# A change to a kernel

A Trainium2 kernel in Tile. Each change is traced through the code before it is run; then its result is given, and at the end why.

## The inputs

From the reference program:

~~~python
kernel_name = 'mk_seq_preln_d1_jaxref_r8_1b1e2f'
_drawn_inputs = setup_inputs
def setup_inputs(seed: int=0):
    np.random.seed(seed)
    _w = jnp.asarray
    def _L0_attn_setup():
        import jax, jax.numpy as jnp
        import numpy as np
        B, T, D = (2, 256, 128)
        H = 16
        HD = D // H
        key = jax.random.key(seed)
        ks = jax.random.split(key, 6)
        s = D ** (-0.5)
        x = jax.random.normal(ks[0], (B, T, D), dtype=jnp.float32)
        Wq = jax.random.normal(ks[1], (D, D), dtype=jnp.float32) * s
        Wk = jax.random.normal(ks[2], (D, D), dtype=jnp.float32) * s
        Wv = jax.random.normal(ks[3], (D, D), dtype=jnp.float32) * s
        Wo = jax.random.normal(ks[4], (D, D), dtype=jnp.float32) * s
        bo = jnp.zeros((D,), dtype=jnp.float32)
        return {'x': x, 'Wq': Wq, 'Wk': Wk, 'Wv': Wv, 'Wo': Wo, 'bo': bo}
    _L0_attn_in = _L0_attn_setup()
    def _L0_ffn_setup():
        import jax, jax.numpy as jnp
        import numpy as np
        TEMPERATURE = 1.0
        TOPK = 2
        key = jax.random.key(seed)
        ks = jax.random.split(key, 6)
        S, B, H, F, E = (256, 4, 128, 512, 8)
        x = jax.random.normal(ks[0], (S, B, H), dtype=jnp.float32)
        gate_w = jax.random.normal(ks[1], (E, H), dtype=jnp.float32) * (1.0 / np.sqrt(H))
        w1 = jax.random.normal(ks[2], (E, H, F), dtype=jnp.float32) * (1.0 / np.sqrt(H))
        b1 = jnp.zeros((E, F), dtype=jnp.float32)
        w2 = jax.random.normal(ks[3], (E, F, H), dtype=jnp.float32) * (1.0 / np.sqrt(F))
        b2 = jnp.zeros((E, H), dtype=jnp.float32)
        return {'x': x, 'gate_w': gate_w, 'w1': w1, 'b1': b1, 'w2': w2, 'b2': b2}
    _L0_ffn_in = _L0_ffn_setup()
    _d = {'L0_attn_x': _L0_attn_in['x'], 'L0_attn_Wq': _L0_attn_in['Wq'], 'L0_attn_Wk': _L0_attn_in['Wk'], 'L0_attn_Wv': _L0_attn_in['Wv'], 'L0_attn_Wo': _L0_attn_in['Wo'], 'L0_attn_bo': _L0_attn_in['bo'], 'L0_ffn_gate_w': _L0_ffn_in['gate_w'], 'L0_ffn_w1': _L0_ffn_in['w1'], 'L0_ffn_b1': _L0_ffn_in['b1'], 'L0_ffn_w2': _L0_ffn_in['w2'], 'L0_ffn_b2': _L0_ffn_in['b2']}
    _x0 = _d['L0_attn_x']
    _d['L0_attn_x'] = jax.random.normal(jax.random.fold_in(jax.random.key(seed), 1), (8, 512, 128), dtype=_x0.dtype)
    del _x0
    return _d
def setup_inputs(seed=0):
    import zlib
    import numpy as np
    out = dict(_drawn_inputs(seed))
    spreads = {'L0_attn_bo': (0.0, 0.1), 'L0_ffn_b1': (0.0, 0.274), 'L0_ffn_b2': (0.0, 0.1)}
    factors = {}
    for name, (base, spread) in spreads.items():
        noise = np.random.default_rng([zlib.crc32(name.encode()), seed]).standard_normal(out[name].shape)
        drawn = base * np.exp(spread * noise) if base else spread * noise
        out[name] = jnp.asarray(drawn.astype(out[name].dtype))
    for name, factor in factors.items():
        out[name] = (out[name] * factor).astype(out[name].dtype)
    return out
~~~

## The kernel

This version passes the check below. Parts that the changes do not touch are left out, as marked.

~~~python
from contextlib import ExitStack
import concourse.bass as bass
import concourse.tile as tile
from concourse import mybir
from concourse.bass import ts
from concourse.masks import make_identity, make_causal_mask
from concourse._compat import with_exitstack
F32 = mybir.dt.float32
I32 = mybir.dt.int32
BF16 = mybir.dt.bfloat16
AF = mybir.ActivationFunctionType
ALU = mybir.AluOpType
AX = mybir.AxisListType
PSUM = bass.MemoryType.PSUM
DRAM = bass.MemoryType.DRAM
P = 128
# ... lines 17 to 19 left out
def preln_attn_moe(ctx: ExitStack, tc: tile.TileContext, x, wq, wk, wv, wo, bo,
                   gate_w, w1, b1, w2, b2, out):
    nc = tc.nc
    V = nc.vector
    B, T, D = x.shape
    E, _, F = w1.shape
    H, HD = 16, 8
    NT = T // P
    G, HG = 4, 4
    NP = H // 2
    FC = F // P
    SCALE = HD ** -0.5
# ... lines 32 to 38 stand in the diff
        (((0, 1, 0), (1, 1, 2 * P)),),
    )
    T_UNITS = (
        (((0, 0, 0),), ((1, 0, 0),)),
# ... lines 43 to 55 stand in the diff
    dram = ctx.enter_context(tc.tile_pool(name="dram", bufs=2, space=DRAM))
    slots = ctx.enter_context(tc.tile_pool(name="slots", bufs=1, space=DRAM))
    ps_sc = ctx.enter_context(tc.tile_pool(name="ps_sc", bufs=4, space=PSUM))
    ps_mm = ctx.enter_context(tc.tile_pool(name="ps_mm", bufs=3, space=PSUM))
    ps_o = ctx.enter_context(tc.tile_pool(name="ps_o", bufs=1, space=PSUM))
    def load_x(b):
        t = const.tile([P, NT, D], F32, tag=f"x{b}", name=f"x_{b}")
        nc.sync.dma_start(out=t, in_=x[b].rearrange("(c p) d -> p c d", p=P))
        return t
    xt = {0: load_x(0)}
    def load_w(w, name):
        t = const.tile([P, D], F32, tag=name, name=name)
# ... lines 68 to 73 left out
    xt[1] = load_x(1)
    ident = const.tile([P, P], F32, tag="ident", name="ident")
# ... lines 76 to 85 left out
    ones = const.tile([P, E], F32, tag="ones", name="ones")
# ... lines 87 to 90 left out
    ones_bf = const.tile([P, P], BF16, tag="onesbf", name="ones_bf")
    nc.gpsimd.memset(ones_bf, 1.0)
    empty = const.tile([P, XROW], F32, tag="empty", name="empty")
# ... lines 94 to 96 left out
    def packed_buffers(k):
        q2 = const.tile([P, H, T], BF16, tag=f"q2{k}", name=f"q2{k}")
        k2 = const.tile([P, H, T], BF16, tag=f"k2{k}", name=f"k2{k}")
        nc.sync.dma_start(out=k2[KS : KS + 2], in_=ones_bf)
        q2_buf.append(q2)
        k2_buf.append(k2)
        va = const.tile([P, NT, H, VC], F32, tag=f"va{k}", name=f"va{k}")
        nc.gpsimd.memset(va[:, :, :, HD:], 1.0)
        va_buf.append(va)
        pm = const.tile([P, HG, 4, 4], F32, tag=f"pm{k}", name=f"pm{k}")
        nc.gpsimd.memset(pm, NEG)
        pm_buf.append(pm)
    packed_buffers(0)
# ... lines 110 to 128 stand in the diff
        yield -0.5
        nc.gpsimd.memset(lower_bf, 1.0)
        nc.gpsimd.affine_select(
            out=lower_bf, in_=lower_bf, pattern=[[1, P]], compare_op=ALU.is_gt,
            fill=0.0, base=0, channel_multiplier=-1,
        )
        nc.gpsimd.iota(
# ... lines 136 to 142 stand in the diff
            )
        for e in range(E):
            nc.gpsimd.memset(rev[:, :, e : e + 1], float(E - e))
        gw_raw = const.tile([E, D], F32, tag="gwraw", name="gw_raw")
# ... lines 147 to 154 stand in the diff
            nc.tensor.transpose(pt[:, :n], src, ident[:n, :n])
            nc.vector.tensor_copy(
                dst if n == E else dst.rearrange("p e c -> p (e c)"), pt[:, :n]
# ... lines 158 to 174 stand in the diff
            pieces.append((
# ... lines 176 to 184 stand in the diff
                    empty.unsqueeze(1).to_broadcast([P, m, XROW]),
                ))
# ... lines 187 to 203 stand in the diff
        )
        for c in range(NT):
            nc.vector.tensor_scalar(
# ... lines 207 to 213 stand in the diff
        xnT = work.tile([P, T], F32, tag=f"xnT{name[0]}", name=f"xnT_{name}", bufs=1)
        nc.scalar.copy(xnT, pt)
        return xn, xnT
    packed, shifted, attended, added = set(), set(), set(), set()
    def project():
        by_fours = []
        for n, w in (("wq4", wq_sb), ("wk4", wk_sb)):
            w4 = const.tile([P, D], F32, tag=n, name=n)
            nc.scalar.copy(
                w4.rearrange("k (g d h) -> k g d h", g=G, h=HG),
                w.rearrange("k (g h d) -> k g d h", g=G, h=HG),
            )
            by_fours.append(w4)
        for b in range(B):
# ... lines 228 to 235 stand in the diff
                k_parts = slots.tile([G, 3, HD, HG, T], BF16, tag="kparts", name="kparts_0")
            else:
                q_parts = dram.tile([5, HD, H, T], BF16, tag="qparts", name=f"qparts_{b}")
                k_parts = dram.tile([3, HD, H, T], BF16, tag="kparts", name=f"kparts_{b}")
            part, rest, pq = {}, {}, {}
            def dense(s, w):
                pq[s] = mm_tile(f"pq_{b}_{s}")
                if b == 0:
                    w = by_fours[s]
                nc.tensor.matmul(pq[s], lhsT=w, rhs=xnT, start=True, stop=True)
                part[s] = work.tile([P, 3, T], BF16, tag="part", name=f"part_{b}_{s}")
                nc.scalar.copy(part[s][:, 0, :], pq[s])
            def first_rest(s):
                rest[s] = work.tile([P, T], F32, tag="rest", name=f"rest_{b}_{s}")
# ... lines 250 to 334 left out
        late = []
        def transposed(b, g, nh):
            pt = mm_tile(f"nmTp_{b}_{g}").bitcast(BF16)
            nc.tensor.transpose(
                pt[:32, :P], nh.rearrange("p l n u t -> p (l n u t)"), ident_bf
            )
            nmT = small.tile([32, P], BF16, tag="nmT", name=f"nmT_{b}_{g}")
            nc.scalar.copy(nmT, pt[:32, :P])
            late.append(lambda: rows(b, g, nmT))
        def rows(b, g, nmT):
            for l in range(2):
                (nc.scalar if b == 0 else nc.sync).dma_start(
                    out=q2_buf[b % 2][KS + l : KS + l + 1, HG * g : HG * g + HG],
                    in_=nmT[16 * l : 16 * l + 16],
                )
            shifted.add((b, g, 2))
# ... lines 351 to 408 left out
    def in_order(ins):
        for last in (selects[0], indirect[0]):
            if last is not None:
                tc.add_manual_dep(
# ... lines 413 to 419 left out
    def attend():
        products, late, on = [], [], {}
# ... lines 422 to 457 left out
                on[b] = work.tile([P, NT, D], F32, tag="on", name=f"on_{b}", bufs=1)
# ... lines 459 to 491 left out
        for b in range(B):
            for g in range(G):
# ... lines 494 to 496 left out
                for i, unit in enumerate(T_UNITS):
                    pts = []
                    for pr in range(2):
# ... lines 500 to 516 left out
                        for at in ((0,), (0, 3), (0,))[i]:
# ... lines 518 to 521 left out
                            selects[0] = nc.gpsimd.affine_select(
                                out=d, in_=d, pattern=[[0, 2], [1, P]],
                                compare_op=ALU.is_ge, fill=0.0, base=0,
                                channel_multiplier=-1,
                            )
                        pts.append(pt)
                        go_on()
                    products.append(lambda b=b, g=g, pts=pts, unit=unit, i=i: product(
                        b, g, pts, unit, i == 0, i == 2))
                attended.add((b, g))
        t = B
        while products or late:
            t += 0.5 / 24
            yield t
# ... lines 536 to 555 stand in the diff
                    pl[:, c * E : (c + 1) * E], lhsT=x2T[:, ts(c, P)], rhs=gwT,
                    start=True, stop=True,
                )
            def t8(tag, dtype=F32):
                return small.tile([P, NT, E], dtype, tag=tag, name=f"{tag}_{b}", bufs=1)
            def t1(tag):
                return small.tile([P, NT], F32, tag=tag, name=f"{tag}_{b}", bufs=1)
# ... lines 563 to 579 stand in the diff
            for k in range(2):
                m = gate[:, b, k, :]
# ... lines 582 to 590 stand in the diff
                    left = t8("left")
                    V.scalar_tensor_tensor(left, f, -2.0, pb, ALU.mult, ALU.add)
                yield soon()
            sel = t8("sel", BF16)
            V.tensor_tensor(
# ... lines 596 to 601 stand in the diff
            else:
                V.tensor_copy(before[:, 0, :], carry[b - 1])
            for c in range(NT):
# ... lines 605 to 612 stand in the diff
                start=True, stop=False,
            )
            nc.tensor.matmul(
                pr[:, : NT * E], lhsT=ones_bf,
# ... lines 617 to 792 stand in the diff
                tc.declare_no_dep(
# ... lines 794 to 891 stand in the diff
        def store(left):
            while len(done) > left:
                b, c, n = done.pop(0)
                nc.sync.dma_start(
                    out=out[b].rearrange("(c p) d -> p c d", p=P)[:, c : c + n],
                    in_=xt[b][:, c : c + n],
# ... lines 898 to 905 stand in the diff
                    "p (j c d) -> p j c d", j=2, c=NT
                )
# ... lines 908 to 914 stand in the diff
                    for other in tiled[k]:
                        tc.add_manual_dep(
                            ins.ins, other.name,
                            mybir.DependencyInfo(
                                mybir.DependencyClass.Sync, mybir.DependencyReason.DATA
                            ),
# ... lines 921 to 927 stand in the diff
                            xt[b][:, c, :], y[:, j, c, :], gate[:, b, j, c : c + 1],
# ... lines 929 to 939 stand in the diff
    }
    lanes = []
    with tc.manual_schedule(engines=ORDERED):
        for gen in (setup(), project(), shifts(), attend(), route(), experts(), sums()):
            lanes.append([next(gen), len(lanes), gen])
        while lanes:
            lane = min(lanes)
            try:
                lane[0] = max(lane[0], next(lane[2]))
            except StopIteration:
                lanes.remove(lane)
# ... lines 951 to 953 left out
def kernel(**inputs):
# ... lines 955 to 961 left out
    for name in _INS:
        a = _np.ascontiguousarray(inputs[name])
        arrays[f"in_{name}_dram"] = a
        args.append(nc.dram_tensor(f"in_{name}_dram", a.shape, _mybir.dt.from_np(a.dtype), kind="ExternalInput").ap())
    for i, (shape, dtype) in enumerate(_OUTS):
        dt = _mybir.dt.from_np(_np.dtype(dtype))
        args.append(nc.dram_tensor(f"out_{i}_dram", shape, dt, kind="ExternalOutput").ap())
# ... lines 969 to 972 left out
~~~

## The check

Each version is built for the chip and then run in the instruction-level simulator with its race detector on. The run must end, and the outputs must be finite and agree with the reference within bounds. A version can fail by a data race, a semaphore race, a deadlock, NaN or inf, wrong values, a read of memory that it has not written, or a refusal by the build. The simulator fills memory that was never written with NaN and refuses most reads of bytes that still belong to an earlier tile. Tile gives a tile its slot at its first write; tiles of one tag take their slots in the order in which the code first writes them, while other ready work may be reordered; a deadlock over slots is found when the kernel is built.

## Change 1, to the kernel above

~~~diff
--- before.py
+++ after.py
@@ -32,7 +32,7 @@
     KS = 72
     LEAD = 0.55
     WARM = 40
-    XB = 4
+    XB = 3
     S_UNITS = (
         (((0, 3, 0),), ((1, 3, 0),)),
         (((0, 0, 0), (0, 2, P)), ((1, 0, 0), (1, 2, P))),
@@ -43,13 +43,24 @@
         (((0, 1, 0), (0, 3, 3 * P)), ((1, 1, 0), (1, 3, 3 * P))),
         (((0, 2, 0), (1, 2, 2 * P)),),
     )
-    GROUPS = ((0, 1, 2, 3), (4, 5, 6), (7,))
+    GROUPS = ((0, 1, 2, 3, 4, 5, 6), (7,))
     def tiles_of(n):
         return (2 * n * T + E * (P - 1)) // P
-    MAXT = max(tiles_of(len(g)) for g in GROUPS)
-    WROW = F + FC
+    def sure_tiles(n):
+        return -(-(2 * n * T - E * (P - 1)) // P)
+    STEPS = []
+    for k, b in ((0, 1), (0, 3), (0, 5), (0, 6), (1, 7)):
+        n = GROUPS[k].index(b) + 1
+        last = n == len(GROUPS[k])
+        given = sum(m for j, _, m, _ in STEPS if j == k)
+        STEPS.append((k, b, tiles_of(n) - given if last else sure_tiles(n) // 4 * 4 - given, last))
+    MAXT = max(m for _, _, m, _ in STEPS)
+    WROW = F + FC + D
     XROW = D + 2
     NTOK = max(len(g) for g in GROUPS) * T
+    NEW = 2 * P if len(GROUPS[0]) == 1 else T + P
+    ROOM = (len(GROUPS[0]) * T + P, T)
+    SPARE = E - 1
     const = ctx.enter_context(tc.tile_pool(name="const", bufs=1))
     work = ctx.enter_context(tc.tile_pool(name="work", bufs=2))
     small = ctx.enter_context(tc.tile_pool(name="small", bufs=2))
@@ -110,19 +121,19 @@
     def mm_tile(name):
         return ps_mm.tile([P, T], F32, tag="mm", name=name)
     lower_bf = const.tile([P, P], BF16, tag="lowerbf", name="lower_bf")
-    number = const.tile([1, MAXT, E], F32, tag="number", name="number")
-    slot_no = const.tile([P, MAXT], F32, tag="slotno", name="slot_no")
+    number = const.tile([P, MAXT, E], F32, tag="number", name="number")
+    place_no = const.tile([P, MAXT], F32, tag="placeno", name="place_no")
+    room = [const.tile([P, E + 1], F32, tag=f"room{k}", name=f"room{k}") for k in range(2)]
     token = const.tile([P, NT], F32, tag="token", name="token")
     gwT = const.tile([P, E], F32, tag="gwT", name="gwT")
     b1T = const.tile([P, E, FC], F32, tag="b1T", name="b1T")
     wrows = slots.tile([E, P, WROW], F32, tag="wrows", name="wrows")
     w2_sb = const.tile([P, FC * E * D], F32, tag="w2", name="w2_sb")
-    b2_sb = const.tile([3, E * D], BF16, tag="b2", name="b2_sb")
     xs, ys = [], []
-    for k, g in enumerate(GROUPS):
-        n = tiles_of(len(g))
-        xs.append(slots.tile([n * P, XROW], F32, tag=f"xs{k}", name=f"xs{k}"))
-        ys.append(slots.tile([2 * NTOK + n * P, D], F32, tag=f"ys{k}", name=f"ys{k}"))
+    for k in range(2):
+        n = E * ROOM[k] + SPARE * P
+        xs.append(slots.tile([n, XROW], F32, tag=f"xs{k}", name=f"xs{k}"))
+        ys.append(slots.tile([2 * NTOK + MAXT * P, D], F32, tag=f"ys{k}", name=f"ys{k}"))
     def setup():
         yield -0.95
         packed_buffers(1)
@@ -136,7 +147,12 @@
             number, pattern=[[1, MAXT], [0, E]], base=0, channel_multiplier=0,
             allow_small_or_imprecise_dtypes=True,
         )
-        for t in (slot_no, token):
+        for k in range(2):
+            nc.gpsimd.iota(
+                room[k], pattern=[[ROOM[k], E + 1]], base=0, channel_multiplier=0,
+                allow_small_or_imprecise_dtypes=True,
+            )
+        for t in (place_no, token):
             nc.gpsimd.iota(
                 t, pattern=[[P, t.shape[1]]], base=0, channel_multiplier=1,
                 allow_small_or_imprecise_dtypes=True,
@@ -147,8 +163,6 @@
         nc.sync.dma_start(out=gw_raw, in_=gate_w)
         b1_raw = const.tile([E * FC, P], F32, tag="b1raw", name="b1_raw")
         nc.sync.dma_start(out=b1_raw, in_=b1.rearrange("e (c f) -> (e c) f", f=P))
-        b2_raw = const.tile([E, D], F32, tag="b2raw", name="b2_raw")
-        nc.sync.dma_start(out=b2_raw, in_=b2)
         yield 0.4
         for dst, src, n in ((gwT, gw_raw, E), (b1T, b1_raw, E * FC)):
             pt = mm_tile(f"setup_{dst.name}")
@@ -158,17 +172,11 @@
             )
         yield 0.5
         nc.sync.dma_start(
-            out=wrows[:, :, F:].rearrange("e p c -> p e c"), in_=b1T
+            out=wrows[:, :, F : F + FC].rearrange("e p c -> p e c"), in_=b1T
         )
-        left = b2_raw
-        for l in range(3):
-            part = const.tile([E, D], BF16, tag=f"b2p{l}", name=f"b2p{l}")
-            V.tensor_copy(part, left)
-            nc.sync.dma_start(out=b2_sb[l : l + 1], in_=part)
-            if l < 2:
-                rest = const.tile([E, D], F32, tag=f"b2r{l}", name=f"b2r{l}")
-                V.tensor_tensor(rest, left, part, ALU.subtract)
-                left = rest
+        nc.sync.dma_start(
+            out=wrows[:, :, F + FC :], in_=b2.unsqueeze(1).to_broadcast([E, P, D])
+        )
         pieces = []
         for e in range(E):
             pieces.append((wrows[e, :, 0:F], w1[e]))
@@ -176,9 +184,9 @@
                 w2_sb.rearrange("p (c e h) -> p c e h", c=FC, e=E)[:, :, e],
                 w2[e].rearrange("(c p) h -> p c h", p=P),
             ))
-        for k in range(len(GROUPS)):
+        for k, c0 in ((0, E * ROOM[0] // P), (1, 0)):
             n = xs[k].shape[0] // P
-            for c in range(0, n, 4):
+            for c in range(c0, n, 4):
                 m = min(4, n - c)
                 pieces.append((
                     xs[k].rearrange("(c p) d -> p c d", p=P)[:, c : c + m],
@@ -187,17 +195,18 @@
         for n, (dst, src) in enumerate(pieces):
             yield 0.6 + 0.085 * n
             nc.sync.dma_start(out=dst, in_=src)
-    def layernorm_T(src, name, t):
+    def layernorm_T(src, name, t, each):
         stats = small.tile([P, NT, 6], F32, tag="stats", name=f"stats_{name}")
         mv = small.tile([P, NT, 2], F32, tag="mv", name=f"mv_{name}")
         for c in range(NT):
             nc.vector.bn_stats(stats[:, c, :], src[:, c, :])
             nc.vector.bn_aggr(mv[:, c, :], stats[:, c, :])
+            yield t[0] + each * (c + 1)
         rstd = small.tile([P, NT], F32, tag="rstd", name=f"rstd_{name}")
         ve = small.tile([P, NT], F32, tag="ve", name=f"ve_{name}")
         nc.vector.tensor_scalar(ve, mv[:, :, 1], EPS, None, ALU.add)
         nc.gpsimd.tensor_tensor(rstd, ve, mhalf, ALU.pow)
-        yield t[0]
+        yield t[1]
         xn = work.tile(
             [P, NT, D if name[0] == "a" else XROW], F32, tag=f"xn{name[0]}", name=f"xn_{name}",
             bufs=1 if name[0] == "a" else XB,
@@ -207,7 +216,9 @@
                 xn[:, c, :D], src[:, c, :], mv[:, c, 0:1], rstd[:, c : c + 1],
                 ALU.subtract, ALU.mult,
             )
-        yield t[1]
+            if c < NT - 1:
+                yield t[1] + each * (c + 1)
+        yield t[2]
         pt = mm_tile(f"xnTp_{name}")
         for c in range(NT):
             nc.tensor.transpose(pt[:, ts(c, P)], xn[:, c, :D], ident)
@@ -228,8 +239,10 @@
             yield b - 1.8
             if 0 < b < B - 1:
                 xt[b + 1] = load_x(b + 1)
-            yield b - 1.60
-            _, xnT = yield from layernorm_T(xt[b], f"a{b}", (b - 1.49, b - 1.42))
+            yield b - 1.70
+            _, xnT = yield from layernorm_T(
+                xt[b], f"a{b}", (b - 1.70, b - 1.50, b - 1.41), 0.025
+            )
             yield b - 1.36
             if b == 0:
                 q_parts = slots.tile([G, 5, HD, HG, T], BF16, tag="qparts", name="qparts_0")
@@ -536,20 +549,23 @@
             go_on()
     gate = const.tile([P, B, 2, NT], F32, tag="gate", name="gate")
     pick = const.tile([P, B, 2, NT * E], F32, tag="pick", name="pick")
-    rank = const.tile([P, B, NT * E], F32, tag="rank", name="rank")
-    xn2, carry, slot, owner, begin, scatters = {}, {}, {}, {}, {}, {}
+    xn2, carry, slot, owner, begin = {}, {}, {}, {}, {}
+    row_no, slot_no, given = {}, {}, {}
+    scatters, gathers = {}, {0: [], 1: []}
     def route():
         for b in range(B):
             group = next(g for g in GROUPS if b in g)
-            now = [b + 1.24]
-            def soon(step=0.03 if b == B - 1 else 0.035):
-                now[0] += step
+            now = [b + (1.24 if b < B - 1 else 1.14)]
+            step = 0.012 if b >= B - 2 else 0.018
+            def soon(steps=1.0, step=step):
+                now[0] += steps * step
                 return now[0]
             yield now[0]
+            t = [soon(0), soon(7), soon(4)]
             xn2[b], x2T = yield from layernorm_T(
-                xt[b], f"f{b}", (soon(0.06 if b == B - 1 else 0.09), soon())
-            )
-            yield soon()
+                xt[b], f"f{b}", t, step / 2 if b == B - 1 else step
+            )
+            yield soon(1.5)
             pl = mm_tile(f"pl_{b}")
             for c in range(NT):
                 nc.tensor.matmul(
@@ -563,17 +579,19 @@
             def wide(a):
                 return a.unsqueeze(2).to_broadcast([P, NT, E])
             lg = pl[:, : NT * E].rearrange("p (c e) -> p c e", e=E)
+            yield soon(1.5)
             mx = t1("mx")
             V.tensor_reduce(mx, lg, AX.X, ALU.max)
             ls = t8("ls")
             V.tensor_tensor(ls, lg, wide(mx), ALU.subtract)
             ex = t8("ex")
             nc.scalar.activation(ex, ls, AF.Exp)
-            yield soon()
+            yield soon(1.5)
             sm = t1("sm")
             V.tensor_reduce(sm, ex, AX.X, ALU.add)
             rs = t1("rs")
             V.reciprocal(rs, sm)
+            yield soon()
             pb = t8("pb")
             V.tensor_tensor(pb, ex, wide(rs), ALU.mult)
             left = pb
@@ -582,9 +600,11 @@
                 V.tensor_reduce(m, left, AX.X, ALU.max)
                 eq = t8(f"eq{k}")
                 V.tensor_tensor(eq, left, wide(m), ALU.is_equal)
+                yield soon()
                 V.tensor_tensor(eq, eq, rev, ALU.mult)
                 km = t1(f"km{k}")
                 V.tensor_reduce(km, eq, AX.X, ALU.max)
+                yield soon()
                 f = pick[:, b, k, :].rearrange("p (c e) -> p c e", e=E)
                 V.tensor_tensor(f, eq, wide(km), ALU.is_equal)
                 if k == 0:
@@ -596,6 +616,7 @@
                 sel.rearrange("p c e -> p (c e)"), pick[:, b, 0, :], pick[:, b, 1, :],
                 ALU.add,
             )
+            yield soon()
             before = small.tile([P, NT + 1, E], BF16, tag="before", name=f"before_{b}")
             if b == group[0]:
                 V.memset(before[:, 0, :], 0.0)
@@ -605,8 +626,10 @@
                 V.tensor_tensor(
                     before[:, c + 1, :], before[:, c, :], sel[:, c, :], ALU.add
                 )
+                if c == 1:
+                    yield soon()
             carry[b] = before[:, NT, :]
-            yield soon()
+            yield soon(1.5)
             pr = mm_tile(f"pr_{b}")
             nc.tensor.matmul(
                 pr[:, : NT * E], lhsT=lower_bf, rhs=sel.rearrange("p c e -> p (c e)"),
@@ -617,176 +640,229 @@
                 rhs=before[:, 0:NT, :].rearrange("p c e -> p (c e)"), start=False,
                 stop=True,
             )
-            V.tensor_copy(rank[:, b, :], pr[:, : NT * E])
-            if b == group[-1]:
-                yield soon()
-                yield from dispatch(GROUPS.index(group), soon)
-    def dispatch(k, soon):
-        group = GROUPS[k]
-        b0, n = group[0], len(group)
-        nt = tiles_of(n)
-        pc = mm_tile(f"pc_{k}")
-        nc.tensor.matmul(
-            pc[:, :E], lhsT=ones_bf, rhs=carry[group[-1]], start=True, stop=True
+            yield soon(1.5)
+            k = GROUPS.index(group)
+            at = t8("at")
+            V.tensor_tensor(
+                at, pr[:, : NT * E].rearrange("p (c e) -> p c e", e=E),
+                room[k][:, :E].unsqueeze(1).to_broadcast([P, NT, E]), ALU.add,
+            )
+            mine = small.tile([P, 2, NT * E], F32, tag="mine", name=f"mine_{b}", bufs=1)
+            V.tensor_tensor(
+                mine, pick[:, b],
+                at.rearrange("p c e -> p (c e)").unsqueeze(1).to_broadcast([P, 2, NT * E]),
+                ALU.mult,
+            )
+            yield soon()
+            place = small.tile([P, 2 * NT], F32, tag="place", name=f"place_{b}", bufs=1)
+            V.tensor_reduce(
+                place, mine.rearrange("p j (c e) -> p (j c) e", e=E), AX.X, ALU.add
+            )
+            slot[b] = small.tile([P, 2 * NT], I32, tag="slot", name=f"slot_{b}", bufs=XB)
+            V.tensor_copy(slot[b], place)
+            yield soon()
+            V.tensor_copy(xn2[b][:, :, D], place[:, 0:NT])
+            V.tensor_scalar(
+                xn2[b][:, :, D + 1], token, float((b - group[0]) * T), None, ALU.add
+            )
+            yield soon()
+            lanes.append([now[0], 100 + b, scatter(k, b, now[0])])
+            for s, (_, after, _, _) in enumerate(STEPS):
+                if after == b:
+                    yield from dispatch(s, soon)
+    def dispatch(s, soon):
+        k, b, m, last = STEPS[s]
+        pc = mm_tile(f"pc_{s}")
+        nc.tensor.matmul(pc[:, :E], lhsT=ones_bf, rhs=carry[b], start=True, stop=True)
+        yield soon()
+        def row(tag, dtype=F32, n=E):
+            return small.tile([P, n], dtype, tag=tag, name=f"{tag}_{s}", bufs=1)
+        def kept(tag, shape, dtype):
+            return const.tile(shape, dtype, tag=f"{tag}{s}", name=f"{tag}_{s}")
+        have = row("have", I32)
+        V.tensor_scalar(have, pc[:, :E], float(P - 1 if last else 0), None, ALU.add)
+        V.tensor_scalar(have, have, 7, None, ALU.arith_shift_right)
+        free = row("free")
+        V.tensor_copy(free, have)
+        yield soon()
+        if k in given:
+            V.tensor_tensor(free, free, given[k], ALU.subtract)
+        ends = row("ends")
+        V.tensor_tensor_scan(ends, ones, free, 0.0, ALU.mult, ALU.add)
+        first = row("first")
+        V.tensor_tensor(first, ends, free, ALU.subtract)
+        yield soon()
+        begins = row("begins", n=E + 1)
+        if k in given:
+            V.tensor_tensor(begins[:, :E], given[k], first, ALU.subtract)
+            V.scalar_tensor_tensor(
+                begins[:, :E], begins[:, :E], float(P), room[k][:, :E], ALU.mult, ALU.add
+            )
+        else:
+            V.scalar_tensor_tensor(
+                begins[:, :E], first, -float(P), room[k][:, :E], ALU.mult, ALU.add
+            )
+        V.scalar_tensor_tensor(
+            begins[:, E:], ends[:, E - 1 :], -float(P), room[k][:, E:], ALU.mult, ALU.add
         )
-        def row(tag, dtype=F32):
-            return small.tile([P, E], dtype, tag=tag, name=f"{tag}_{k}", bufs=1)
-        up = row("up", I32)
-        V.tensor_scalar(up, pc[:, :E], float(P - 1), None, ALU.add)
-        V.tensor_scalar(up, up, 7, None, ALU.arith_shift_right)
-        tiles = row("tiles")
-        V.tensor_copy(tiles, up)
-        ends = row("ends")
-        V.tensor_tensor_scan(ends, ones, tiles, 0.0, ALU.mult, ALU.add)
-        first = row("first")
-        V.tensor_tensor(first, ends, tiles, ALU.subtract)
-        V.tensor_scalar(first, first, float(P), None, ALU.mult)
-        at = small.tile([P, n * NT, E], F32, tag="at", name=f"at_{k}", bufs=1)
+        steps = row("steps")
+        V.tensor_tensor(steps, begins[:, 1:], begins[:, :E], ALU.subtract)
+        yield soon()
+        past = small.tile([P, m, E], F32, tag="past", name=f"past_{s}", bufs=1)
         V.tensor_tensor(
-            at, rank[:, b0 : b0 + n, :].rearrange("p b (c e) -> p (b c) e", e=E),
-            first.unsqueeze(1).to_broadcast([P, n * NT, E]), ALU.add,
+            past, ends.unsqueeze(1).to_broadcast([P, m, E]), number[:, :m, :], ALU.is_le
         )
-        slot[k] = small.tile([P, 2, n * NT], I32, tag="slot", name=f"slot_{k}", bufs=len(GROUPS))
+        own = row("own", n=m)
+        V.tensor_reduce(own, past, AX.X, ALU.add)
         yield soon()
-        for j in range(2):
-            mine = small.tile(
-                [P, n * NT, E], F32, tag="mine", name=f"mine_{k}_{j}", bufs=1
-            )
-            V.tensor_tensor(
-                mine.rearrange("p (b c) e -> p b (c e)", b=n),
-                at.rearrange("p (b c) e -> p b (c e)", b=n),
-                pick[:, b0 : b0 + n, j, :], ALU.mult,
-            )
-            place = small.tile(
-                [P, n * NT], F32, tag="place", name=f"place_{k}_{j}", bufs=1
-            )
-            V.tensor_reduce(place, mine, AX.X, ALU.add)
-            V.tensor_copy(slot[k][:, j, :], place)
-            if j == 0:
-                for s, b in enumerate(group):
-                    V.tensor_copy(xn2[b][:, :, D], place[:, ts(s, NT)])
-                    V.tensor_scalar(xn2[b][:, :, D + 1], token, float(s * T), None, ALU.add)
+        owner[s] = kept("owner", [1, m], I32)
+        V.tensor_scalar(owner[s], own[0:1], float(E - 1), None, ALU.min)
+        begin[s] = kept("begin", [1, m], I32)
+        V.tensor_scalar(begin[s], own[0:1], float(E - 1), float(D), ALU.min, ALU.mult)
         yield soon()
-        past = small.tile([1, nt, E], F32, tag="past", name=f"past_{k}", bufs=1)
         V.tensor_tensor(
-            past, ends[0:1].unsqueeze(1).to_broadcast([1, nt, E]), number[:, :nt, :],
-            ALU.is_le,
+            past, past, steps.unsqueeze(1).to_broadcast([P, m, E]), ALU.mult
         )
-        own = small.tile([1, nt], F32, tag="own", name=f"own_{k}", bufs=1)
-        V.tensor_reduce(own, past, AX.X, ALU.add)
-        owner[k] = small.tile([1, nt], I32, tag="owner", name=f"owner_{k}", bufs=len(GROUPS))
-        V.tensor_scalar(owner[k], own, float(E - 1), None, ALU.min)
-        begin[k] = small.tile([1, nt], I32, tag="begin", name=f"begin_{k}", bufs=len(GROUPS))
-        V.tensor_scalar(begin[k], own, float(E - 1), float(D), ALU.min, ALU.mult)
-        t = soon((0.09, 0.044, 0.037)[k])
-        lanes.append([t, 100 + k, scatter(k, t)])
-    def scatter(k, t):
-        b0, n = GROUPS[k][0], len(GROUPS[k])
+        jump = row("jump", n=m)
+        V.tensor_reduce(jump, past, AX.X, ALU.add)
+        yield soon()
+        slot_no[s] = kept("slotno", [P, m], F32)
+        V.scalar_tensor_tensor(
+            slot_no[s], jump, begins[:, 0:1], place_no[:, :m], ALU.add, ALU.add
+        )
+        row_no[s] = kept("rowno", [1, m], I32)
+        V.tensor_copy(row_no[s], slot_no[s][0:1])
+        if not last:
+            yield soon()
+            taken = row("taken")
+            V.tensor_scalar(taken, first, -1.0, float(m), ALU.mult, ALU.add)
+            V.scalar_tensor_tensor(taken, taken, 0.0, free, ALU.max, ALU.min)
+            if k in given:
+                V.tensor_tensor(given[k], given[k], taken, ALU.add)
+            else:
+                given[k] = const.tile([P, E], F32, tag=f"given{k}", name=f"given_{k}")
+                V.tensor_copy(given[k], taken)
+        if len(GROUPS[k]) > 1 and b == GROUPS[k][-2]:
+            fill = small.tile([1, E], I32, tag="fill", name=f"fill_{s}", bufs=1)
+            V.tensor_tensor(fill, pc[0:1, :E], room[k][0:1, :E], ALU.add)
+            yield soon(3)
+            _, found = nc.values_load_multi_w_load_instructions(
+                fill, engines=[mybir.EngineType.SP],
+                min_val=0, max_val=E * ROOM[k] - NEW,
+                skip_runtime_bounds_check_because="an expert has room for all tokens",
+            )
+            for e in range(E):
+                nc.sync.dma_start(
+                    out=xs[k][bass.ds(found[e], NEW)].rearrange("(p a) d -> p a d", p=P),
+                    in_=empty.unsqueeze(1).to_broadcast([P, NEW // P, XROW]),
+                )
+    def scatter(k, b, t):
         sent = []
-        for i in range(n * NT):
-            if i > 0:
-                t += (0.09, 0.044, 0.037)[k]
-                yield t
+        for i in range(NT):
             for j in range(2):
                 ins = nc.gpsimd.indirect_dma_start(
                     out=xs[k],
                     out_offset=bass.IndirectOffsetOnAxis(
-                        ap=slot[k][:, j, i : i + 1], axis=0
+                        ap=slot[b][:, j * NT + i : j * NT + i + 1], axis=0
                     ),
-                    in_=xn2[b0 + i // NT][:, i % NT, :], in_offset=None,
+                    in_=xn2[b][:, i, :], in_offset=None,
                 )
                 in_order(ins)
-                for other in sent:
+                for other in sent + [a for o in GROUPS[k] if o < b for a in scatters[o]]:
                     tc.declare_no_dep(
                         ins.ins, other, reason="every token and choice has its own slot"
                     )
+                for other in gathers[k]:
+                    tc.declare_no_dep(
+                        ins.ins, other, reason="no slot of a tile given out is written"
+                    )
                 sent.append(ins.ins)
-        scatters[k] = sent
+                if (i, j) != (NT - 1, 1):
+                    t += 0.03 if b >= B - 2 else 0.055
+                    yield t
+        scatters[b] = sent
     tiled = {}
-    def when(k, i):
-        t0, pace = TILES_AT[k]
+    def when(s, i):
+        t0, pace = TILES_AT[s]
         return t0 + pace * i
     def experts():
-        tiles = [(k, i) for k, g in enumerate(GROUPS) for i in range(tiles_of(len(g)))]
+        tiles = [(s, i) for s, step in enumerate(STEPS) for i in range(step[2])]
         wt, yo, at, xg, to = {}, {}, {}, {}, {}
         spare_q = q2_buf[0].rearrange("p h t -> p (h t)").bitcast(F32)
         spare_k = k2_buf[0].rearrange("p h t -> p (h t)").bitcast(F32)
         WTS, XGS = H * T // 2 // WROW, H * T // 2 // (4 * XROW)
-        fetched = [0, 0]
-        def ahead(k):
-            return 3 if k == 0 else WTS - 1
-        def behind(k):
-            return 1 if k == 0 else 2
+        fetched = [0, 0, 0]
+        def quad(s, i):
+            first = i - i % 4
+            return first, min(4, STEPS[s][2] - first)
+        def after(s, i):
+            return when(s, quad(s, i)[0]) >= B
+        def ahead(s, i):
+            return WTS - 2 if after(s, i) else 3
+        def behind(s, i):
+            return 2 if after(s, i) else 1
         def fetch_to(n):
             while fetched[0] < min(n, len(tiles)):
-                k, i = tiles[fetched[0]]
-                if k not in owner:
+                s, i = tiles[fetched[0]]
+                if s not in owner:
                     return
-                e = nc.sync.value_load(owner[k][0:1, i : i + 1], min_val=0, max_val=E - 1)
-                if k == 0:
-                    wt[k, i] = work.tile(
-                        [P, WROW], F32, tag="wt", name=f"wt_{k}_{i}", bufs=4
+                e = nc.sync.value_load(owner[s][0:1, i : i + 1], min_val=0, max_val=E - 1)
+                if after(s, i):
+                    wt[s, i] = spare_q[:, ts(fetched[1] % WTS, WROW)]
+                    fetched[1] += 1
+                else:
+                    wt[s, i] = work.tile(
+                        [P, WROW], F32, tag="wt", name=f"wt_{s}_{i}", bufs=5
                     )
-                else:
-                    wt[k, i] = spare_q[:, ts(fetched[1] % WTS, WROW)]
-                    fetched[1] += 1
                 fetched[0] += 1
                 nc.sync.dma_start(
-                    out=wt[k, i],
+                    out=wt[s, i],
                     in_=wrows[bass.ds(e, 1)].rearrange("o p w -> p (o w)"),
                 )
-        def quad(k, i):
-            first = i - i % 4
-            return first, min(4, tiles_of(len(GROUPS[k])) - first)
-        def rows(first, m):
-            return slice(first * P, (first + m) * P)
-        def second(k, i, hT):
-            first, m = quad(k, i)
+        def second(s, i, hT):
+            first, m = quad(s, i)
             if i == first:
-                yo[k, first] = work.tile([P, 4, D], F32, tag="yo", name=f"yo_{k}_{i}")
-            py = mm_tile(f"py_{k}_{i}")[:, :D]
-            nc.tensor.matmul(
-                py, lhsT=ones_bf[0:3, :], rhs=b2_sb[:, bass.ds(at[k, i], D)],
-                start=True, stop=False,
-            )
+                yo[s, first] = work.tile([P, 4, D], F32, tag="yo", name=f"yo_{s}_{i}")
+            py = mm_tile(f"py_{s}_{i}")[:, :D]
             for c in range(FC):
                 nc.tensor.matmul(
-                    py, lhsT=hT[:, c, :], rhs=w2_sb[:, bass.ds(at[k, i] + c * E * D, D)],
-                    start=False, stop=(c == FC - 1),
-                )
-            if k == 0:
-                nc.vector.tensor_copy(yo[k, first][:, i - first, :], py)
-            else:
-                nc.scalar.copy(yo[k, first][:, i - first, :], py)
+                    py, lhsT=hT[:, c, :], rhs=w2_sb[:, bass.ds(at[s, i] + c * E * D, D)],
+                    start=(c == 0), stop=(c == FC - 1),
+                )
+            V.tensor_tensor(
+                yo[s, first][:, i - first, :], py, wt[s, i][:, F + FC :], ALU.add
+            )
         sent = {k: [] for k in range(len(GROUPS))}
-        def store(k, i):
-            first, m = quad(k, i)
+        def store(s, i):
+            k, b, _, last = STEPS[s]
+            first, m = quad(s, i)
             if i == first:
-                x = xg[k, first]
-                other = small.tile([P, 4], F32, tag="other", name=f"other_{k}_{i}")
+                x = xg[s, first]
+                other = small.tile([P, 4], F32, tag="other", name=f"other_{s}_{i}")
                 V.tensor_tensor(
-                    other[:, :m], x[:, :m, D], slot_no[:, first : first + m],
+                    other[:, :m], x[:, :m, D], slot_no[s][:, first : first + m],
                     ALU.not_equal,
                 )
-                goal = small.tile([P, 4], F32, tag="goal", name=f"goal_{k}_{i}")
+                goal = small.tile([P, 4], F32, tag="goal", name=f"goal_{s}_{i}")
                 V.scalar_tensor_tensor(
                     goal[:, :m], other[:, :m], float(NTOK), x[:, :m, D + 1],
                     ALU.mult, ALU.add,
                 )
-                gap = small.tile([P, 4], F32, tag="gap", name=f"gap_{k}_{i}")
-                V.scalar_tensor_tensor(
-                    gap[:, :m], x[:, :m, D], 0.0, slot_no[:, first : first + m],
-                    ALU.is_lt, ALU.mult,
-                )
-                V.tensor_tensor(goal[:, :m], goal[:, :m], gap[:, :m], ALU.add)
-                to[k, first] = small.tile([P, 4], I32, tag="to", name=f"to_{k}_{i}", bufs=3)
-                V.tensor_copy(to[k, first][:, :m], goal[:, :m])
+                if last:
+                    gap = small.tile([P, 4], F32, tag="gap", name=f"gap_{s}_{i}")
+                    V.scalar_tensor_tensor(
+                        gap[:, :m], x[:, :m, D], 0.0, place_no[:, first : first + m],
+                        ALU.is_lt, ALU.mult,
+                    )
+                    V.tensor_tensor(goal[:, :m], goal[:, :m], gap[:, :m], ALU.add)
+                to[s, first] = small.tile([P, 4], I32, tag="to", name=f"to_{s}_{i}", bufs=3)
+                V.tensor_copy(to[s, first][:, :m], goal[:, :m])
             ins = nc.gpsimd.indirect_dma_start(
                 out=ys[k],
                 out_offset=bass.IndirectOffsetOnAxis(
-                    ap=to[k, first][:, i - first : i - first + 1], axis=0
+                    ap=to[s, first][:, i - first : i - first + 1], axis=0
                 ),
-                in_=yo[k, first][:, i - first, :], in_offset=None,
+                in_=yo[s, first][:, i - first, :], in_offset=None,
             )
             in_order(ins)
             for other in sent[k]:
@@ -794,98 +870,114 @@
                     ins.ins, other, reason="every slot has its own row, or one nobody reads"
                 )
             sent[k].append(ins.ins)
-            if i == tiles_of(len(GROUPS[k])) - 1:
+            if last and i == STEPS[s][2] - 1:
                 tiled[k] = sent[k]
-        def gather(k, i):
-            first, m = quad(k, i)
-            if k == 0:
-                t = work.tile([P, 4, XROW], F32, tag="xg", name=f"xg_{k}_{i}")
+        def gather(s, i):
+            k, b, _, last = STEPS[s]
+            first, m = quad(s, i)
+            if after(s, i):
+                q = len([a for a in xg if after(*a)]) % XGS
+                t = spare_k[:, ts(q, 4 * XROW)].rearrange("p (a d) -> p a d", a=4)
             else:
-                q = len([a for a in xg if a[0] > 0]) % XGS
-                t = spare_k[:, ts(q, 4 * XROW)].rearrange("p (a d) -> p a d", a=4)
-            xg[k, i] = t
-            ins = nc.sync.dma_start(
-                out=t[:, :m, :],
-                in_=xs[k][rows(first, m)].rearrange("(a p) d -> p a d", p=P),
-            )
-            for other in scatters[k]:
-                tc.add_manual_dep(
-                    ins.ins, other.name,
-                    mybir.DependencyInfo(
-                        mybir.DependencyClass.Sync, mybir.DependencyReason.DATA
-                    ),
-                    reason="rows of any scatter may stand here",
-                )
-        def transposed(k, i):
-            first, m = quad(k, i)
+                t = work.tile([P, 4, XROW], F32, tag="xg", name=f"xg_{s}_{i}")
+            xg[s, i] = t
             _, found = nc.values_load_multi_w_load_instructions(
-                begin[k][0:1, first : first + m], engines=[mybir.EngineType.PE],
+                row_no[s][0:1, first : first + m], engines=[mybir.EngineType.SP],
+                min_val=0, max_val=E * ROOM[k] + SPARE * P - P,
+                skip_runtime_bounds_check_because="the first slot of a tile",
+            )
+            for j in range(m):
+                ins = nc.sync.dma_start(
+                    out=t[:, j, :], in_=xs[k][bass.ds(found[j], P)]
+                )
+                assert all(o in scatters for o in GROUPS[k] if o <= b)
+                for o in GROUPS[k]:
+                    for other in scatters.get(o, ()):
+                        if o > b:
+                            tc.declare_no_dep(
+                                ins.ins, other, reason="no slot of a tile given out is written"
+                            )
+                        else:
+                            tc.add_manual_dep(
+                                ins.ins, other.name,
+                                mybir.DependencyInfo(
+                                    mybir.DependencyClass.Sync, mybir.DependencyReason.DATA
+                                ),
+                                reason="rows of any scatter may stand here",
+                            )
+                gathers[k].append(ins.ins)
+        def transposed(s, i):
+            first, m = quad(s, i)
+            _, found = nc.values_load_multi_w_load_instructions(
+                begin[s][0:1, first : first + m], engines=[mybir.EngineType.PE],
                 min_val=0, max_val=(E - 1) * D,
                 skip_runtime_bounds_check_because="a count, and its maximum is clamped",
             )
             for j in range(m):
-                at[k, first + j] = found[j]
-            pt = mm_tile(f"xgTp_{k}_{i}")
+                at[s, first + j] = found[j]
+            pt = mm_tile(f"xgTp_{s}_{i}")
             for j in range(m):
-                nc.tensor.transpose(pt[:, ts(j, P)], xg[k, i][:, j, :D], ident)
-            t = work.tile([P, T], F32, tag="xgT", name=f"xgT_{k}_{i}")
+                nc.tensor.transpose(pt[:, ts(j, P)], xg[s, i][:, j, :D], ident)
+            t = work.tile([P, T], F32, tag="xgT", name=f"xgT_{s}_{i}")
             nc.scalar.copy(t[:, : m * P], pt[:, : m * P])
             return t
-        quads = [(k, i) for k, i in tiles if quad(k, i)[0] == i]
-        yield when(0, -4)
+        quads = [(s, i) for s, i in tiles if quad(s, i)[0] == i]
+        turned = {}
+        def loads():
+            t = 0
+            for s, i in quads:
+                t = max(t, when(s, i + 1) - (0.22 if after(s, i) else 0.16))
+                yield t
+                while s not in row_no or STEPS[s][1] not in scatters:
+                    t += 0.01
+                    yield t
+                gather(s, i)
+        def turns():
+            for s, i in quads:
+                yield when(s, i + 1) - min(0.05, 1.3 * TILES_AT[s][1])
+                turned[s, i] = transposed(s, i)
+        yield when(0, 0)
         fetch_to(3)
-        gather(0, 0)
-        yield when(0, 0.8)
-        nxt = transposed(0, 0)
+        lanes.append([when(0, 0), 200, loads()])
+        lanes.append([when(0, 0), 201, turns()])
         late = []
-        for n, (k, i) in enumerate(tiles):
-            first, m = quad(k, i)
-            if i == first:
-                xgT = nxt
-                q = quads.index((k, i))
-                follow = quads[q + 1 : q + 2 + (k > 0)]
-            yield when(k, i + 1)
-            if k == 0:
-                ph = mm_tile(f"ph_{k}_{i}")
-                hT = work.tile([P, FC, P], F32, tag="hT", name=f"hT_{k}_{i}")
+        for n, (s, i) in enumerate(tiles):
+            first, m = quad(s, i)
+            yield when(s, i + 1)
+            if after(s, i):
+                ph = ps_sc.tile([P, T], F32, tag="sc", name=f"ph_{s}_{i}")
+                hT = work.tile([P, 2, T], F32, tag="pt", name=f"hT_{s}_{i}", bufs=6)
+                hT = hT[:, 0, :].rearrange("p (c t) -> p c t", c=FC)
             else:
-                ph = ps_sc.tile([P, T], F32, tag="sc", name=f"ph_{k}_{i}")
-                hT = work.tile([P, 2, T], F32, tag="pt", name=f"hT_{k}_{i}", bufs=6)
-                hT = hT[:, 0, :].rearrange("p (c t) -> p c t", c=FC)
+                ph = mm_tile(f"ph_{s}_{i}")
+                hT = work.tile([P, FC, P], F32, tag="hT", name=f"hT_{s}_{i}")
             for c in range(FC):
                 nc.tensor.matmul(
-                    ph[:, ts(c, P)], lhsT=wt[k, i][:, ts(c, P)],
-                    rhs=xgT[:, ts(i - first, P)], start=True, stop=True,
+                    ph[:, ts(c, P)], lhsT=wt[s, i][:, ts(c, P)],
+                    rhs=turned[s, first][:, ts(i - first, P)], start=True, stop=True,
                 )
             for c in range(FC):
-                bias = wt[k, i][:, F + c : F + c + 1]
-                if k > 0 or n % 2 == 0:
+                bias = wt[s, i][:, F + c : F + c + 1]
+                if c < FC - 1 if after(s, i) else n % 2 == 0:
                     nc.scalar.activation(hT[:, c, :], ph[:, ts(c, P)], AF.Relu, bias=bias)
                 else:
                     nc.vector.tensor_scalar(
                         hT[:, c, :], ph[:, ts(c, P)], bias, 0.0, ALU.add, ALU.max
                     )
-            yield when(k, i + 1.4)
-            ready = late[: max(0, len(late) + 1 - behind(k))]
+            yield when(s, i + 1.4)
+            ready = late[: max(0, len(late) + 1 - behind(s, i))]
             del late[: len(ready)]
             for part in ready:
                 second(*part)
-            yield when(k, i + 1.7)
+            yield when(s, i + 1.7)
             for part in ready:
                 store(*part[:2])
-            late.append((k, i, hT))
-            fetch_to(n + 1 + ahead(k))
-            if follow:
-                if i == first:
-                    for at_quad in follow:
-                        if at_quad not in xg:
-                            gather(*at_quad)
-                if i == first + min(2, m - 1):
-                    nxt = transposed(*follow[0])
+            late.append((s, i, hT))
+            fetch_to(n + 1 + ahead(s, i))
         for part in late:
-            yield when(k, i + 2)
+            yield when(s, i + 2)
             second(*part)
-            yield when(k, i + 2.2)
+            yield when(s, i + 2.2)
             store(*part[:2])
     def sums():
         t, done = 0, []
@@ -898,8 +990,9 @@
                 )
         for k, group in enumerate(GROUPS):
             last = k == len(GROUPS) - 1
-            t = max(t, when(k, tiles_of(len(group)) + (4 if last else 7)))
-            for s, b in enumerate(group):
+            s, m = [(s, step[2]) for s, step in enumerate(STEPS) if step[0] == k][-1]
+            t = max(t, when(s, m + 4))
+            for n, b in enumerate(group):
                 yield t
                 spare = q2_buf[1].rearrange("p h t -> p (h t)").bitcast(F32)
                 y = spare[:, ts(b % 4, 2 * NT * D)].rearrange(
@@ -908,7 +1001,7 @@
                 for j in range(2):
                     ins = (nc.scalar if last and j else nc.sync).dma_start(
                         out=y[:, j],
-                        in_=ys[k][j * NTOK + s * T : j * NTOK + (s + 1) * T].rearrange(
+                        in_=ys[k][j * NTOK + n * T : j * NTOK + (n + 1) * T].rearrange(
                             "(c p) d -> p c d", p=P
                         ),
                     )
@@ -921,7 +1014,7 @@
                             reason="a row may come from any tile",
                         )
                 for c in range(NT):
-                    t += 0.05
+                    t += 0.05 if last else 0.014
                     yield t
                     for j in range(2):
                         V.scalar_tensor_tensor(
@@ -929,11 +1022,11 @@
                             xt[b][:, c, :], ALU.mult, ALU.add,
                         )
                     store(0)
-                    n = NT // 2 if b == B - 1 else NT
-                    if (c + 1) % n == 0:
-                        done.append((b, c + 1 - n, n))
+                    m = NT // 2 if b == B - 1 else NT
+                    if (c + 1) % m == 0:
+                        done.append((b, c + 1 - m, m))
         store(0)
-    TILES_AT = ((6.35, 0.05), (8.35, 0.03), (9.29, 0.03))
+    TILES_AT = ((3.2, 0.24), (5.3, 0.12), (7.5, 0.055), (8.4, 0.03), (9.1, 0.03))
     ORDERED = {
         mybir.EngineType.PE, mybir.EngineType.Activation, mybir.EngineType.DVE,
         mybir.EngineType.SP,
~~~

### Trace

1. Hunks in order.
- Constants: XB 4→3; GROUPS becomes 7+1 batches; STEPS; MAXT; WROW 516→644; ROOM, SPARE, NEW.
- Tiles: `number` on 128 partitions, `place_no`, `room`; `b2_sb` gone; `xs`/`ys` resized.
- setup: room iotas; b2 broadcast into `wrows`; xs[0] prefilled only past its rooms.
- `layernorm_T`: more yields while `stats`/`mv` live.
- route: finer yields; `at`, `mine`, `place`, `slot` per batch; batch 7 starts at 8.14.
- dispatch: per step; `given`, `begins`, `row_no`, `slot_no`, late fill.
- scatter: per batch, new `declare_no_dep` against gathers.
- experts: lanes `loads` and `turns`, rings of 6 and 7, bias from `wt`.
- sums: new start times.

2. STEPS. `sure_tiles(2)` = ceil(1032/128) = 9, cut to 8. n=4: ceil(3080/128)=25, cut to 24, so 16. n=6: 41, cut to 40, so 16. Last: tiles_of(7)=8184//128=63, minus 40 = 23. Group 1: 15. MAXT=23. The sum of floor(count/128) over 8 experts is at least (total−1016)/128, so a non-last step always finds enough full tiles.

3. Address arithmetic. `ROOM`=(3712, 512). `begins[e]` = room + (given−first)·128, and `jump` telescopes to begins[own]−begins[0], so slot_no = room[own] + (given+i−first)·128 + p, as wanted. Past all experts, own=8 gives 29696 + (i−ends[7])·128. Needed tiles are at least 56−40=16 of 23, so 7 spares, equal to SPARE; in group 1, 15−8=7. Greatest row 29696+768=30464 equals the `max_val` E·3712+896−128. `taken` = min(max(m−first,0), free) counts exactly the tiles given.

4. Are all gathered rows of xs[0] written? Prefill covers tiles 232..238, the spares. Steps 0 to 2 take full tiles only. Step 3 may take a partial tile: its rows up to count6 come from scatters, and the rest must come from the fill at b=5, `bass.ds(found[e], NEW)` with 640 rows from count5. The rounded end is at most count6+127 ≤ count5+639. Largest start 7·3712+3072=29056 equals E·ROOM−NEW. Closed.

5. Can the fill erase a row? It starts at count5, so scatters 0..5 lie below it. Scatter 6 begins near 7.606 while the fill is emitted near 6.99, and no `declare_no_dep` names the fill, so scatter 6 stays ordered after it.

6. New no-dep between gathers and later scatters. A non-last step gives out whole tiles below the present count, and later batches write at or above that count. Gather (0,4) at 4.24 reads expert rows under the count after b=1; scatter 2 (3.79 to 4.17) writes above. For o > b, a partly emitted scatter is absent from `scatters`, which merely leaves an automatic wait. For o ≤ b the code adds a Sync dependency on each scatter. No overlap of bytes.

7. Lane times. Route uses 30.5 steps before dispatch and 7 more to `row_no`. Step 0: 2.24+0.549=2.789; owner 2.88; row_no 2.915; scatter 1 ends 3.174. `fetch_to(3)` at 3.2, gather at 3.28, transpose at 3.39, matmul at 3.44: each key exists. Step 1: scatter ends 5.174, gather 5.26; (1,0) weights fetched at 5.288, used 5.42. Step 2: scatter 7.174, gather 7.395. Step 3: scatter 7.816, gather 8.21. Step 4: route 8.14+0.366=8.506, scatter 8.716, gather 8.91.

8. `tiled[0]` before sums? Tile (3,22) is stored during (4,1), at 9.1+2.7·0.03=9.181; sums starts at when(3,27)=9.21. It holds with 0.03 to spare.

9. Weight rings. Before the switch, ahead 3 and behind 1 leave tiles n..n+3 live, 4 of 5 slots. After it, late holds n−1 and n and fetches reach n+4, so 6 live of WTS=4096//644=6. `second` now reads `wt` bias late, and that is counted here. The switch is at (2,12), 8.16; q2_buf[0] last served batch 6. Gather (2,12) takes k2_buf[0] at 7.995, also batch 6's. XGS=7: seven quads, then (4,0) reuses slot 0, whose readers are long emitted.

10. Pool `xg`, 2 slots: a gather needs quad q−2's reads, emitted before it. `xgT`: the new turn comes at most 1.3 tiles early, with only the previous quad live. `stats`/`mv`: f{b} spans b+1.24..1.44 and a{b+3} spans b+1.30..1.60, two live in two slots.

11. PSUM `mm`, 3 slots. In step 2 `pc` is held from 6.789 until `fill` near 6.93, while xgTp (6.81), ph (6.86) and py (6.908) are emitted. If slots went strictly in rotation, ph would need pc's slot, since the `oqp` tile of `attend` also falls between them, while the DVE add of py, whose matmuls follow those of ph on PE, precedes `fill`: a deadlock. The scheduler takes slots from a free pool, and xgTp and ph have their readers emitted at once, so one is free. `pr` is held 1.5 steps around b+1.71, near project b+3; how long `pq` is held stands in left-out lines, so nothing is claimed.

12. Batch 7 layernorm now reads xt[7] from 8.14 rather than 8.24. Whether attend's tail has added everything by then depends on left-out lines. This remains an open risk of wrong values, without printed evidence.

13. Gaps and destinations. Non-last steps have no empty rows, so skipping `gap` is sound. Last steps use `place_no` up to 23·128−1, and `ys` has 2·NTOK+23·128 rows. The `empty` column values are set in left-out lines. Real rows carry place and token offset; `other` compares place 0 with slot_no, both exact integers below 2^24.

14. Operands. py (PSUM) plus `wt` (SBUF) into SBUF on DVE has one PSUM input; `fill` likewise. `ph` of 512 fp32 fits one bank. The b2 part of `wrows` is written at 0.5, before the fetch at 3.2; the last of the 28 pieces, a prefill, goes out at about 2.9.

15. Space per partition: wt +4624 bytes; xn −2080, b2_sb −2048, b2 temporaries about −2304, rank −1024, number −512, past −512; kept rows about +1250. The net is a decrease.

16. Weighing: no printed line shows a fault. The riskiest new access is the gather from xs[0] without order against later scatters; `sure_tiles(n) // 4 * 4` together with the shift without rounding up closes it. Residual risk is the `mm` slots and the earlier batch-7 read. The forecast is a pass.

Verdict before the run: it passes the check (chance of passing: 73 in 100).

### Result

The version passed the check. It also gave the right result on a Trainium2 chip.

## Why change 1 passed

A near version failed with a data race:

~~~text
RaceCondition: Single-core race (core 0)
READ(xs0_134) without proper synchronization with prior op WRITE(xs0_134) that updates DMASW3_49 to 32, but this READ only waited on DMASW3_49 >= 16. Both are SDMA packets (numbered per (queue, engine) ring, over the whole run, in the order their producers registered them): prior is packet #11 on SWDGE queue 0 (qPoolDynamic) engine 0; current is packets on HWDGE queue of SP (qSPDynamicHW) engines 0,1,2,3,4,5,6,7,8,9,10,11,12,13,14,15 (#138 on engine 0): different DMA queues, and nothing but a waited semaphore orders packets across queues. Remedy: wait the earlier DMA's semaphore before issuing [cut]
[cut]
~~~

From that version to this one (the hunks that bear on the fault; one other is left out):

~~~diff
--- before.py
+++ after.py
@@ -891,4 +891,5 @@
                     out=t[:, j, :], in_=xs[k][bass.ds(found[j], P)]
                 )
+                assert all(o in scatters for o in GROUPS[k] if o <= b)
                 for o in GROUPS[k]:
                     for other in scatters.get(o, ()):
@@ -922,16 +923,25 @@
             return t
         quads = [(s, i) for s, i in tiles if quad(s, i)[0] == i]
-        yield when(0, -2)
+        turned = {}
+        def loads():
+            t = 0
+            for s, i in quads:
+                t = max(t, when(s, i + 1) - (0.22 if after(s, i) else 0.16))
+                yield t
+                while s not in row_no or STEPS[s][1] not in scatters:
+                    t += 0.01
+                    yield t
+                gather(s, i)
+        def turns():
+            for s, i in quads:
+                yield when(s, i + 1) - min(0.05, 1.3 * TILES_AT[s][1])
+                turned[s, i] = transposed(s, i)
+        yield when(0, 0)
         fetch_to(3)
-        gather(0, 0)
-        yield when(0, 0.8)
-        nxt = transposed(0, 0)
+        lanes.append([when(0, 0), 200, loads()])
+        lanes.append([when(0, 0), 201, turns()])
         late = []
         for n, (s, i) in enumerate(tiles):
             first, m = quad(s, i)
-            if i == first:
-                xgT = nxt
-                q = quads.index((s, i))
-                follow = quads[q + 1 : q + 2 + after(s, i)]
             yield when(s, i + 1)
             if after(s, i):
@@ -965,13 +975,4 @@
             late.append((s, i, hT))
             fetch_to(n + 1 + ahead(s, i))
-            if follow:
-                if i == first:
-                    for at_quad in follow:
-                        if at_quad not in xg and at_quad[0] in row_no:
-                            gather(*at_quad)
-                if i == first + min(2, m - 1):
-                    if follow[0] not in xg:
-                        gather(*follow[0])
-                    nxt = transposed(*follow[0])
         for part in late:
             yield when(s, i + 2)
@@ -1026,5 +1027,5 @@
                         done.append((b, c + 1 - m, m))
         store(0)
-    TILES_AT = ((3.4, 0.24), (5.4, 0.12), (7.5, 0.055), (8.4, 0.03), (9.1, 0.03))
+    TILES_AT = ((3.2, 0.24), (5.3, 0.12), (7.5, 0.055), (8.4, 0.03), (9.1, 0.03))
     ORDERED = {
         mybir.EngineType.PE, mybir.EngineType.Activation, mybir.EngineType.DVE,
~~~

One weak point is the gather of step 0. In this code it must be written after every scatter of batches 0 and 1, because a scatter written later meets `for other in gathers[k]` with `declare_no_dep`, and the loop over `scatters.get(o, ())` in the earlier gather does not see it.

In the near version `gather(0, 0)` followed `yield when(0, -2)`, at 3.4−0.48 = 2.92. `row_no` stood at 2.915, but scatter 1 runs from 2.789 to 3.174 in steps of 0.055. Three of its eight DMAs were written by then. `scatters.get(o, ())` returned nothing for batch 1, and the other five were declared free of the gather.

The message fits: an SP read of xs0 waited for 16 where the SWDGE write brings 32. If packets count from 0, one per scatter DMA, #11 is scatter 1's fourth, written at 2.954. That pairing is likely, since the message names no instruction.

Here `loads()` gathers only after `STEPS[s][1] not in scatters` is false, and the assert checks it. The first gather falls at 3.28. The rule comes from the code; the message and the DMA page agree that only a waited semaphore orders DMAs on different queues.

The trace in hindsight. Step 7 decided it: it places each step's scatter end before its first gather (3.174 against 3.28, 8.716 against 8.91). It used times alone and never cited `while s not in row_no or STEPS[s][1] not in scatters`; step 16 credits whole-tile allocation, which covers later batches only.

Step 7 has one false number: "(1,0) weights fetched at 5.288". `owner[1]` exists from 4.879, and tile (0,6) calls `fetch_to(10)` at 5.048, so the fetch is earlier and still safe.

Steps 11 and 12 left doubts over `mm` slots and the batch 7 read, partly on left-out lines. The pass shows the build found no deadlock, and the simulator and chip results show no wrong value from that read.

To carry over. When dependencies are added by hand from a list that a generator fills only at its end, and later writers are declared independent of the reader, check that the list is complete when the reader is written.
